# A change to a kernel

A Trainium2 kernel in Tile. Each change is traced through the code before it is run; then its result is given, and at the end why.

## The inputs

The reference program's inputs, by name, type and shape:

~~~text
L0_attn_x: float32 [32, 256, 128]
L0_attn_Wkqv: float32 [16, 128, 264]
L0_attn_bkqv: float32 [16, 264]
L0_attn_Wp: float32 [128, 128]
L0_attn_bp: float32 [128]
L0_ffn_gate_w: float32 [16, 128]
L0_ffn_e_bias: float32 [16]
L0_ffn_gate_proj: float32 [16, 64, 128]
L0_ffn_up_proj: float32 [16, 64, 128]
L0_ffn_down_proj: float32 [16, 128, 64]
L0_ffn_shared_gate_w: float32 [64, 128]
L0_ffn_shared_up_w: float32 [64, 128]
L0_ffn_shared_down_w: float32 [128, 64]
L1_attn_wq: float32 [128, 128]
L1_attn_wk: float32 [128, 128]
L1_attn_wv: float32 [128, 128]
L1_attn_wo: float32 [128, 128]
L1_ffn_w1: float32 [128, 512]
L1_ffn_b1: float32 [512]
L1_ffn_w2: float32 [512, 128]
L1_ffn_b2: float32 [128]
~~~

## The kernel

This version passes the check below. Parts that the changes do not touch are left out, as marked.

~~~python
import math
from contextlib import ExitStack
import concourse.bass as bass
import concourse.tile as tile
from concourse import mybir
from concourse._compat import with_exitstack
from concourse.masks import make_identity
F32 = mybir.dt.float32
BF16 = mybir.dt.bfloat16
AF = mybir.ActivationFunctionType
ALU = mybir.AluOpType
AX = mybir.AxisListType
PSUM = bass.MemoryType.PSUM
P = 128
B, N, D = 32, 256, 128
T = B * N
TG = 4
GT = TG * P
NG = T // GT
QUAD = 4
EPS = 1e-5
H = 16
DH = D // H
ROWS = 32
HG = P // ROWS
NHG = H // HG
NE, INTER = 16, 64
# ... lines 28 to 32 left out
class Net:
    def __init__(self, ctx, tc, w, out):
# ... lines 35 to 43 left out
        for g in range(NG):
            t = const.tile([P, TG, D], F32, name=f"x{g}")
            eng = nc.sync if g % 2 == 0 else nc.gpsimd
            eng.dma_start(out=t, in_=x[g * GT : (g + 1) * GT, :].rearrange("(t p) d -> p t d", p=P))
            self.xg.append(t)
# ... lines 49 to 58 left out
    def stats(self, pool, quad):
        nc = self.nc
        n = QUAD * TG
        mv = pool.tile([P, n, 2], F32, tag="mv", name=f"mv{quad}")
        for i in range(n):
            st = pool.tile([P, nc.vector.BN_STATS_DIM], F32, tag="st", bufs=4, name=f"st{quad}_{i}")
            nc.vector.bn_stats(st, self.xg[quad * QUAD + i // TG][:, i % TG, :])
            nc.vector.bn_aggr(mv[:, i, :], st)
        rstd = pool.tile([P, n], F32, tag="rstd", name=f"rstd{quad}")
        nc.scalar.activation(rstd, mv[:, :, 1], AF.Sqrt, bias=self.eps)
        nc.vector.reciprocal(rstd, rstd)
        return mv, rstd
    def normed(self, pool, psum, tag, g, mv, rstd, bufs=2):
        nc = self.nc
        xn = pool.tile([P, TG, D], F32, tag="xn", bufs=2, name=f"xn{g}")
        for t in range(TG):
            i = (g % QUAD) * TG + t
# ... lines 76 to 78 left out
        ps = psum.tile([P, GT], F32, tag=tag, name=f"xnT_ps{g}")
        for t in range(TG):
            nc.tensor.transpose(ps[:, t * P : (t + 1) * P], xn[:, t, :], self.ident)
        xT = pool.tile([P, GT], F32, tag="xT", bufs=bufs, name=f"xT{g}")
# ... lines 83 to 86 left out
        ps = psum.tile([P, TG, D], F32, tag=tag, name=f"y_ps{g}")
        for t in range(TG):
            nc.tensor.transpose(ps[:, t, :], yT[:, t * P : (t + 1) * P], self.ident)
        nc.vector.tensor_add(self.xg[g], ps, self.xg[g])
    def value_tiles(self, pool, n):
        nc = self.nc
        tiles = []
        for i in range(2):
            va = pool.tile([P, n, H, ROWS], F32, name=f"va{i}")
            nc.gpsimd.memset(va, 0.0)
            nc.gpsimd.memset(va[:, :, :, DH : DH + 1], 1.0)
            tiles.append(va)
        return tiles
    def causal_attention(self, prep):
        nc, tc = self.nc, self.tc
        scale = 1.0 / math.sqrt(D)
        with (
            tc.tile_pool(name="a0w", bufs=1) as wp,
            tc.tile_pool(name="a0", bufs=2) as pool,
            tc.tile_pool(name="a0ps", bufs=2, space=PSUM) as psum,
        ):
            w_v = wp.tile([P, D], F32, name="w_v")
            m_all = wp.tile([P, H, D], F32, name="m_all")
            m_bias = wp.tile([P, H], F32, name="m_bias")
            c_w = wp.tile([P, H], F32, name="c_w")
            c_0 = wp.tile([P, H], F32, name="c_0")
            bv, bp = self.load_row(wp, "bv"), self.load_row(wp, "bp")
            ones = wp.tile([P, P], F32, name="ones")
            nc.gpsimd.memset(ones, 1.0)
            mask = wp.tile([P, N], F32, name="mask")
            nc.gpsimd.memset(mask, 0.0)
            nc.gpsimd.affine_select(
                out=mask, in_=mask, pattern=[[-1, N]], compare_op=ALU.is_ge,
                fill=MASKED, base=P, channel_multiplier=1,
            )
            vas = self.value_tiles(wp, TG)
            w_p = self.load(wp, "wp")
            halves = []
            for i in range(2):
                half = [
                    pool.tile([P, HG, N], F32, tag=t, bufs=3, name=f"{n}{i}").rearrange("p h (l d) -> p (h l) d", l=2)
                    for t, n in (("p1", "wq"), ("pa", "wk"))
                ]
                for h in range(0, H // 2, HG):
                    for x, n, eng in zip(half, ("wq", "wk"), (nc.scalar, nc.sync)):
                        o = i * H // 2 + h
                        eng.dma_start(out=x[:, h : h + HG], in_=self.w[n][:, o : o + HG])
# ... lines 134 to 143 stand in the diff
            for h in range(H):
                wq, wk = (x[:, h % (H // 2)] for x in halves[h // (H // 2)])
                nc.tensor.matmul(vecs[:, 0, h : h + 1], wk, bq[:, h : h + 1], start=True, stop=True)
                nc.tensor.matmul(vecs[:, 1, h : h + 1], wq, bk[:, h : h + 1], start=True, stop=True)
            bb = wp.tile([P, H], F32, name="bb")
            nc.vector.tensor_mul(bb, bq, bk)
            nc.tensor.matmul(vecs[:, 2], ones, bb, start=True, stop=True)
            nc.vector.tensor_copy(m_bias, vecs[:, 0])
            nc.vector.tensor_copy(c_w, vecs[:, 1])
            nc.vector.tensor_copy(c_0, vecs[:, 2])
            stat = {}
            def statistics(g):
                q = g // QUAD
                if q not in stat:
                    stat[q] = [
                        pool.tile([P, QUAD * TG] + x, F32, tag=n, name=f"{n}{q}") for n, x in (("mv", [2]), ("rstd", []))
                    ]
                for t in range(TG):
                    st = pool.tile([P, nc.vector.BN_STATS_DIM], F32, tag="st", bufs=4, name=f"st{g}_{t}")
                    nc.vector.bn_stats(st, self.xg[g][:, t, :])
                    nc.vector.bn_aggr(stat[q][0][:, (g % QUAD) * TG + t, :], st)
            def deviations(q):
                mv, rstd = stat[q]
                nc.scalar.activation(rstd, mv[:, :, 1], AF.Sqrt, bias=self.eps)
                nc.vector.reciprocal(rstd, rstd)
            def normed(g):
                mv, rstd = stat[g // QUAD]
                xn = pool.tile([P, TG, D], F32, tag="xn", bufs=2, name=f"xn{g}")
                for t in range(TG):
                    i = (g % QUAD) * TG + t
                    nc.vector.tensor_scalar(
                        xn[:, t, :], self.xg[g][:, t, :], mv[:, i, 0:1], rstd[:, i : i + 1], ALU.subtract, ALU.mult
                    )
                nc.gpsimd.tensor_add(
                    self.xg[g], self.xg[g], bp.unsqueeze(1).to_broadcast([P, TG, D])
                )
# ... lines 180 to 193 stand in the diff
                    G["va"][:, :, :, 0:DH],
                    v_ps.rearrange("p t (h d) -> p t h d", h=H),
                    bv.rearrange("p (h d) -> p h d", h=H).unsqueeze(1).to_broadcast([P, TG, H, DH]),
# ... lines 197 to 203 stand in the diff
                nc.vector.tensor_add(cs, c_ps, c_0.unsqueeze(1).to_broadcast([P, TG, H]))
                nc.vector.tensor_scalar(cs, cs, scale, None, ALU.mult)
            def queries(G, hg, js):
                if js[0] == 0:
# ... lines 208 to 214 stand in the diff
                name = f"{G['g']}_{hg}_{i}"
                o = i * N
                xT = G["xT"]
                hs = slice(hg * HG, (hg + 1) * HG)
                lo = pool.tile([P, 2, HG], F32, tag="lo", bufs=3, name=f"lo_{name}")
                p0 = pool.tile([P, HG, P], F32, tag="p0", bufs=3, name=f"p0_{name}")
                p1 = pool.tile([P, HG, N], F32, tag="p1", bufs=3, name=f"p1_{name}")
                def masked(out, x, m, accum):
# ... lines 223 to 236 stand in the diff
                        )
                    for l in range(2):
                        masked(p1[:, j + l], s[:, l], mask, lo[:, 1, j + l : j + l + 1])
                    between[1 + j // 2]()
# ... lines 241 to 253 stand in the diff
                def first(j, copy):
                    ps = psum.tile([P, 2, N], F32, tag="pT", name=f"pa_ps_{name}_{j}")
                    for l in range(2):
                        nc.tensor.transpose(ps[:, l, 0:P], p0[:, j + l], self.ident)
                        nc.tensor.transpose(ps[:, l, P:], p1[:, j + l, 0:P], self.ident)
                    copy(pa[:, j : j + 2], ps)
                def second():
                    ps = psum.tile([P, HG, P], F32, tag="pT", name=f"pb_ps_{name}")
                    for j in range(HG):
                        nc.tensor.transpose(ps[:, j], p1[:, j, P:], self.ident)
                    nc.vector.tensor_copy(pb, ps)
                return (pa, pb), (lambda: first(0, nc.vector.tensor_copy), lambda: first(2, nc.scalar.copy), second)
            def mix(pair):
                G, hg = pair[0][:2]
                av = psum.tile([P, 2, N], F32, tag="av", bufs=1, name=f"av{G['g']}_{hg}")
                va = G["va"]
                for _, _, i, pa, pb in pair:
                    for k in range(2):
                        for j in range(HG):
                            nc.tensor.matmul(
                                av[j * ROWS : (j + 1) * ROWS, i, k * P :], va[:, 2 * i + k, hg * HG + j, :],
                                pb[:, j] if k else pa[:, j], start=k == 0, stop=k == 1,
                            )
                nc.scalar.copy(G["oT"][:, hg], av.rearrange("p i n -> p (i n)"))
            def divided(G, i):
# ... lines 279 to 285 stand in the diff
                            oT[:, hg, (2 * i + k) * P : (2 * i + k + 1) * P],
                            self.ident,
                        )
                    rs = pool.tile([P, H, 1], F32, tag="rs", name=f"rs{g}_{i}_{k}")
# ... lines 290 to 296 stand in the diff
                            sT_ps[:, (2 * i + k) * P : (2 * i + k + 1) * P],
                            G["sa", i][:, k].rearrange("p h d -> p (h d)"), self.ident,
                        )
# ... lines 300 to 306 stand in the diff
                nc.vector.tensor_add(x, pr, x)
            units = [(g, hg, i) for g in range(NG) for hg in range(NHG) for i in range(2)]
# ... lines 309 to 317 stand in the diff
            for q in range(1, NG // QUAD):
                at[q * QUAD * per - 8].append(lambda q=q: deviations(q))
            for g in range(NG - 1):
# ... lines 321 to 330 stand in the diff
                    queries(groups[later[0]], later[1], (2 * later[2], 2 * later[2] + 1))
                half, between = None, (lambda: None,) * 3
                if scored:
                    G, hg, i, p0, p1 = scored
                    turned, between = turn(f"{G['g']}_{hg}_{i}", p0, p1)
                    half = (G, hg, i, *turned)
# ... lines 337 to 343 stand in the diff
                if len(pair) == 2:
                    mix(pair)
                    pair.clear()
                if half:
                    pair.append(half)
                for f in at[n]:
# ... lines 350 to 355 stand in the diff
            deviations(0)
            normed(0)
            tokens(0)
            for js in ((0, 1), (2, 3)):
                queries(groups[0], 0, js)
            values(0)
            constants(0)
            scored = None
# ... lines 364 to 369 stand in the diff
            turned_back(G)
            projected(G)
    def routing_tiles(self, keep, dram):
        nc = self.nc
        ng = NE // NPG
        self.gate_w, self.e_bias = self.load(keep, "gate_w", nc.gpsimd), self.load_row(keep, "e_bias")
        self.before = {}
        for m in (NE, ng):
            self.before[m] = keep.tile([P, m, m], F32, name=f"before{m}")
            nc.gpsimd.memset(self.before[m], 1.0)
            nc.gpsimd.affine_select(
                out=self.before[m], in_=self.before[m], pattern=[[1, m], [-1, m]], compare_op=ALU.is_gt,
                fill=0.0, base=0, channel_multiplier=0,
            )
        self.xt = [dram.tile([P, GT], F32, name=f"xt{g}") for g in range(NG)]
        self.rows = [dram.tile([NE, GT], F32, name=f"rows{g}") for g in range(NG)]
# ... lines 386 to 392 stand in the diff
        groups = range(quad * QUAD, (quad + 1) * QUAD)
        def tile_of(name, shape):
            return pool.tile(shape, F32, tag=name, name=f"{name}{quad}")
        mv, rstd = tile_of("rmv", [P, n, 2]), tile_of("rrstd", [P, n])
        s, c = tile_of("score", [P, n, NE]), tile_of("choice", [P, n, NE])
        wt = tile_of("wt", [P, n, NE])
        def statistics(g):
            for t in range(TG):
                st = pool.tile([P, nc.vector.BN_STATS_DIM], F32, tag="rst", bufs=2, name=f"rst{g}_{t}")
                nc.vector.bn_stats(st, self.xg[g][:, t, :])
                nc.vector.bn_aggr(mv[:, (g % QUAD) * TG + t, :], st)
        def deviations():
            nc.scalar.activation(rstd, mv[:, :, 1], AF.Sqrt, bias=self.eps)
            nc.vector.reciprocal(rstd, rstd)
        parts = {}
        def normed(g):
            xn = parts["xn"] = pool.tile([P, TG, D], F32, tag="rxn", name=f"rxn{g}")
            for t in range(TG):
                i = (g % QUAD) * TG + t
                nc.gpsimd.tensor_scalar(
# ... lines 413 to 419 stand in the diff
            nc.scalar.copy(xT, ps)
# ... lines 421 to 427 stand in the diff
                )
            part = slice((g % QUAD) * TG, (g % QUAD + 1) * TG)
            nc.scalar.activation(s[:, part], logits, AF.Tanh, scale=0.5)
        def compare(part, x, m, out, name):
            k = part.stop - part.start
            a = x[:, part].unsqueeze(3).to_broadcast([P, k, m, m])
            b = x[:, part].unsqueeze(2).to_broadcast([P, k, m, m])
            gt = pool.tile([P, k, m, m], F32, tag=f"gt{m}", name=f"gt{name}")
            nc.vector.tensor_tensor(gt, b, a, ALU.is_gt)
            eq = pool.tile([P, k, m, m], F32, tag=f"eq{m}", name=f"eq{name}")
            nc.vector.tensor_tensor(eq, b, a, ALU.is_equal)
            nc.vector.tensor_mul(eq, eq, self.before[m].unsqueeze(1).to_broadcast([P, k, m, m]))
            nc.vector.tensor_add(gt, gt, eq)
            nc.vector.tensor_reduce(out[:, part], gt, AX.X, ALU.add)
        def best_groups():
            nc.vector.tensor_scalar(s, s, 0.5, 0.5, ALU.mult, ALU.add)
            nc.vector.tensor_add(c, s, self.e_bias.unsqueeze(1).to_broadcast([P, n, NE]))
            c4 = c.rearrange("p n (g e) -> p (n g) e", e=NPG)
            hi, lo = tile_of("rhi", [P, n * ng, 2]), tile_of("rlo", [P, n * ng, 2])
            nc.vector.tensor_tensor(hi, c4[:, :, 0:2], c4[:, :, 2:4], ALU.max)
            nc.vector.tensor_tensor(lo, c4[:, :, 0:2], c4[:, :, 2:4], ALU.min)
            best, nxt, lom = (tile_of(k, [P, n * ng, 1]) for k in ("best", "nxt", "lom"))
            nc.vector.tensor_tensor(best, hi[:, :, 0:1], hi[:, :, 1:2], ALU.max)
            nc.vector.tensor_tensor(nxt, hi[:, :, 0:1], hi[:, :, 1:2], ALU.min)
            nc.vector.tensor_tensor(lom, lo[:, :, 0:1], lo[:, :, 1:2], ALU.max)
            nc.vector.tensor_tensor(nxt, nxt, lom, ALU.max)
            nc.vector.tensor_add(best, best, nxt)
            rank = tile_of("rank_g", [P, n, ng])
            compare(slice(0, n), best.rearrange("p (n g) e -> p n (g e)", g=ng), ng, rank, f"g{quad}")
            kept = tile_of("kept", [P, n, ng])
            nc.vector.tensor_scalar(kept, rank, TOPK_GROUP - 0.5, None, ALU.is_lt)
            nc.vector.tensor_mul(
                c4, c4, kept.rearrange("p n g -> p (n g)").unsqueeze(2).to_broadcast([P, n * ng, NPG])
            )
        def weights(g):
            part = slice((g % QUAD) * TG, (g % QUAD + 1) * TG)
            rank = pool.tile([P, n, NE], F32, tag="rank", name=f"rank{g}")
            compare(part, c, NE, rank, f"e{g}")
            w = wt[:, part]
            nc.vector.scalar_tensor_tensor(w, rank[:, part], TOP_K - 0.5, s[:, part], ALU.is_lt, ALU.mult)
            tot = pool.tile([P, TG, 1], F32, tag="tot", name=f"tot{g}")
            nc.vector.tensor_reduce(tot, w, AX.X, ALU.add)
            nc.vector.tensor_scalar(tot, tot, 1e-20, None, ALU.add)
# ... lines 471 to 477 stand in the diff
            nc.scalar.copy(wT, ps)
            nc.sync.dma_start(out=self.rows[g], in_=wT)
        def each(f):
            return [lambda g=g: f(g) for g in groups]
        return [
            *each(statistics), deviations,
            *(lambda f=f, g=g: f(g) for g in groups for f in (normed, tokens, scored)), best_groups,
            *(lambda f=f, g=g: f(g) for g in groups for f in (weights, turned)),
        ]
    def survey_tiles(self, keep, dram):
        self.w_qkv, self.w_o = self.load(keep, "w_qkv", self.nc.sync), self.load(keep, "w_o", self.nc.sync)
        self.xc = [dram.tile([P, GT], F32, name=f"xc{g}") for g in range(NG)]
        self.rv = keep.tile([P, NG, TG], F32, name="rv")
        self.ra = keep.tile([P, NG, TG, 2, H], F32, name="ra")
        self.ends = keep.tile([P, 2, NG], F32, name="ends")
        self.flag = keep.tile([1, 1], mybir.dt.int32, name="flag")
    def survey(self, pool, psum, g):
        nc = self.nc
        mv = pool.tile([P, TG, 2], F32, tag="smv", name=f"smv{g}")
        xn = pool.tile([P, TG, D], F32, tag="sxn", bufs=1, name=f"sxn{g}")
        for t in range(TG):
            st = pool.tile([P, nc.vector.BN_STATS_DIM], F32, tag="sst", bufs=4, name=f"sst{g}_{t}")
            nc.vector.bn_stats(st, self.xg[g][:, t, :])
            nc.vector.bn_aggr(mv[:, t, :], st)
            nc.gpsimd.tensor_scalar(xn[:, t, :], self.xg[g][:, t, :], mv[:, t, 0:1], None, ALU.subtract)
        rv = self.rv[:, g]
        nc.vector.tensor_scalar(rv, mv[:, :, 1], EPS, None, ALU.add)
        nc.vector.reciprocal(rv, rv)
        ps = psum.tile([P, GT], F32, tag="w", name=f"xc_ps{g}")
        for t in range(TG):
            nc.tensor.transpose(ps[:, t * P : (t + 1) * P], xn[:, t, :], self.ident)
        xc = pool.tile([P, GT], F32, tag="sxc", name=f"sxc{g}")
        nc.scalar.copy(xc, ps)
        nc.sync.dma_start(out=self.xc[g], in_=xc)
        n2 = pool.tile([P, TG, 2 * H], F32, tag="sn2", name=f"sn2_{g}")
        for i in range(2):
            qk = psum.tile([P, 2, 2 * D], F32, tag="w", name=f"sqk{g}_{i}")
            for t in range(2):
                nc.tensor.matmul(
                    qk[:, t], xc[:, (2 * i + t) * P : (2 * i + t + 1) * P], self.w_qkv[:, 0 : 2 * D],
                    start=True, stop=True,
                )
            sq = pool.tile([P, 2, 2 * D], F32, tag="ssq", bufs=1, name=f"ssq{g}_{i}")
            nc.scalar.activation(sq, qk, AF.Square)
            nc.vector.tensor_reduce(
# ... lines 523 to 539 left out
        ps = psum.tile([1, P], F32, tag="w", name="flag_ps")
        nc.tensor.transpose(ps, least, self.ident)
        nc.vector.tensor_reduce(self.flag, ps, AX.X, ALU.min)
    def experts(self, prep):
        nc, tc = self.nc, self.tc
        NCH = NE * INTER // P
        w_g, w_u, w_d, s_g, s_u, s_d = (self.w_e[n] for n in ("w_g", "w_u", "w_d", "s_g", "s_u", "s_d"))
        with (
            tc.tile_pool(name="mo", bufs=2) as pool,
            tc.tile_pool(name="mops", bufs=2, space=PSUM) as psum,
        ):
            def fetched(g):
                xT = pool.tile([P, GT], F32, tag="xT", bufs=3, name=f"bxT{g}")
                nc.sync.dma_start(out=xT, in_=self.xt[g])
                wb = pool.tile([P, NCH, GT], F32, tag="wb", bufs=3, name=f"wb{g}")
# ... lines 555 to 562 left out
            pieces = self.preparation(NG // QUAD - 1, prep, psum, "w")
            ready = fetched(0)
            for g in range(NG):
                xT, wb = ready
                y_ps = psum.tile([P, GT], F32, tag="y", name=f"y_ps{g}")
                for c in range(NCH + 1):
# ... lines 569 to 575 left out
                    g_ps = psum.tile([P, GT], F32, tag="g", name=f"g_ps{g}_{c}")
                    nc.tensor.matmul(g_ps[:m, :], wg, xT, start=True, stop=True)
                    u_ps = psum.tile([P, GT], F32, tag="u", name=f"u_ps{g}_{c}")
                    nc.tensor.matmul(u_ps[:m, :], wu, xT, start=True, stop=True)
                    act = pool.tile([P, GT], F32, tag="act", bufs=3, name=f"act{g}_{c}")
# ... lines 581 to 585 left out
                    if c % 2 == 1 and pieces:
                        pieces.pop(0)()
                yT = pool.tile([P, GT], F32, tag="yT", name=f"yT{g}")
# ... lines 589 to 592 left out
    def queue_after(self, ins, last):
        if last is not None:
            self.tc.add_manual_dep(
                ins.ins, last.ins.name,
# ... lines 597 to 600 left out
    def hyperbolic_attention(self):
# ... lines 602 to 606 left out
        with (
            tc.tile_pool(name="a1w", bufs=1) as wp,
            tc.tile_pool(name="a1", bufs=2) as pool,
            tc.tile_pool(name="a1ps", bufs=2, space=PSUM) as psum,
        ):
# ... lines 612 to 614 left out
            for i in range(3):
                va = wp.tile([P, 2, H, ROWS], F32, name=f"va{i}")
                nc.gpsimd.memset(va, 0.0)
                nc.gpsimd.memset(va[:, :, :, DH : DH + 1], 1.0)
                vas.append(va)
            qa = wp.tile([P, 2, H, ROWS], F32, name="qa")
            nc.gpsimd.memset(qa, 0.0)
            nc.gpsimd.memset(qa[:, :, :, 9:10], 2.0)
            ka = wp.tile([P, 2, H, ROWS], F32, name="ka")
# ... lines 624 to 627 left out
            row_of = wp.tile([P, ROWS], F32, name="row_of")
# ... lines 629 to 633 left out
            def front(b, xT):
                o = (b % 2) * N
                qk = psum.tile([P, 2, 2, D], F32, tag="m", name=f"qk{b}")
                v_ps = psum.tile([P, 2, D], F32, tag="m", name=f"v1_ps{b}")
                for t in range(2):
                    xt = xT[:, o + t * P : o + (t + 1) * P]
                    nc.tensor.matmul(qk[:, t, :, :], xt, w_qkv[:, 0 : 2 * D], start=True, stop=True)
                    nc.tensor.matmul(v_ps[:, t, :], xt, w_qkv[:, 2 * D :], start=True, stop=True)
# ... lines 642 to 649 left out
                nc.scalar.copy(va[:, :, :, 0:DH], v_ps.rearrange("p t (h d) -> p t h d", h=H))
# ... lines 651 to 679 left out
            def turn(b):
                qA = pool.tile([P, NHG, N], F32, tag="qA", name=f"qA{b}")
                qB = pool.tile([P, NHG, N], F32, tag="qB", name=f"qB{b}")
                kT = pool.tile([P, NHG, N], F32, tag="kT", name=f"kT1_{b}")
                for x in (ka, qa):
                    for hg in range(0, NHG, 2):
                        ps = psum.tile([P, 2, N], F32, tag="m", name=f"T1_ps{b}_{hg}")
# ... lines 687 to 702 left out
            def pair(b, hg, j, rows_of, tt):
                qA, qB, kT = rows_of
                tiles = {
                    (part, i): psum.tile([P, 2, N], F32, tag="sc", bufs=6, name=f"sc{part}{b}_{hg}_{j + i}")
                    for part in "AB" for i in range(2)
                }
                for kc in range(2):
                    for part, q, r0 in (("A", qA, j), ("B", qB, (j + 2) % HG)):
                        for i in range(2):
                            rows = slice((r0 + i) * ROWS, (r0 + i + 1) * ROWS)
# ... lines 713 to 725 left out
            def mix(b, hg, c, va, oT):
                av = psum.tile([P, N], F32, tag="m", name=f"av1_{b}_{hg}")
                for kc in range(2):
                    for j in range(HG):
                        nc.tensor.matmul(
                            av[j * ROWS : (j + 1) * ROWS, :], va[:, kc, hg * HG + j, :], c[:, j, kc, :],
# ... lines 732 to 737 left out
            def merge(b, oT):
                g, t0 = b // 2, b % 2 * 2
                sa = pool.tile([P, 2, H, DH], F32, tag="sa", name=f"sa1_{b}")
                for k in range(2):
                    o_ps = psum.tile([P, H, ROWS], F32, tag="m", name=f"o1_ps{b}_{k}")
                    for hg in range(NHG):
                        nc.tensor.transpose(
                            o_ps[:, hg * HG : (hg + 1) * HG, :].rearrange("p h r -> p (h r)"),
# ... lines 746 to 748 left out
                    rs = pool.tile([P, H, 1], F32, tag="rs", name=f"rs1_{b}_{k}")
                    nc.vector.reciprocal(rs, o_ps[:, :, DH : DH + 1])
                    nc.vector.tensor_mul(sa[:, k], o_ps[:, :, 0:DH], rs.to_broadcast([P, H, DH]))
                sT_ps = psum.tile([P, N], F32, tag="m", name=f"sT1_ps{b}")
                for k in range(2):
                    nc.tensor.transpose(
                        sT_ps[:, k * P : (k + 1) * P], sa[:, k].rearrange("p h d -> p (h d)"), self.ident
                    )
                sT = pool.tile([P, N], F32, tag="sT", name=f"sT1_{b}")
                nc.scalar.copy(sT, sT_ps)
                pr = psum.tile([P, 2, D], F32, tag="m", name=f"pr1_{b}")
                for k in range(2):
                    nc.tensor.matmul(pr[:, k, :], sT[:, k * P : (k + 1) * P], w_o, start=True, stop=True)
                x = self.xg[g][:, t0 : t0 + 2, :]
                nc.vector.tensor_add(x, pr, x)
            acts = None
            def statistics(quad):
                nonlocal acts
                n = QUAD * TG
                mv = pool.tile([P, n, 2], F32, tag="mv", name=f"mv{quad}")
                for i in range(n):
                    st = pool.tile([P, nc.vector.BN_STATS_DIM], F32, tag="st", bufs=4, name=f"st{quad}_{i}")
                    nc.vector.bn_stats(st, self.xg[quad * QUAD + i // TG][:, i % TG, :])
                    nc.vector.bn_aggr(mv[:, i, :], st)
                rstd = pool.tile([P, n], F32, tag="rstd", name=f"rstd{quad}")
                acts = self.queue_after(nc.scalar.activation(rstd, mv[:, :, 1], AF.Sqrt, bias=self.eps), acts)
# ... lines 775 to 777 left out
            def begin(b):
                g = b // 2
                if b % 2 == 0:
                    xTs[g] = self.normed(pool, psum, "m", g, *stat)
# ... lines 782 to 785 left out
            last = None
            for b in range(B + 1):
                tts, vs = [], []
                if b + 1 < B and (b + 1) % (2 * QUAD) == 0:
                    stat = statistics((b + 1) // (2 * QUAD))
                if last:
                    ltt, lv = last
# ... lines 793 to 800 left out
                    oT = pool.tile([P, NHG, N], F32, tag="oT", bufs=1, name=f"oT1_{b - 1}")
                for hg in range(NHG):
                    if b < B:
                        tt = pool.tile([P, HG, 2, N], F32, tag="tt", bufs=5, name=f"tt{b}_{hg}")
                        for j in range(0, HG, 2):
                            pair(b, hg, j, rows_of, tt)
                        v = pool.tile([P, HG, 2, N], F32, tag="v", bufs=6, name=f"v{b}_{hg}")
                        nc.vector.scalar_tensor_tensor(v, tt, 2.0, tt, ALU.add, ALU.mult)
                        tts.append(tt)
                        vs.append(v)
                    if last:
                        c = lv[hg]
                        acts = self.queue_after(nc.scalar.activation(c, c, AF.Ln, bias=1.0), acts)
                        acts = self.queue_after(nc.scalar.activation(c, c, AF.Exp, scale=-1.0), acts)
# ... lines 815 to 819 left out
                if last:
                    merge(b - 1, oT)
                if b < B:
                    last = (tts, vs)
                    rows_of = next_rows if b + 1 < B else None
    def far_attention(self):
        nc, tc = self.nc, self.tc
        w_qkv, w_o = self.w_qkv, self.w_o
        with (
            tc.tile_pool(name="a2w", bufs=1) as wp,
            tc.tile_pool(name="a2", bufs=2) as pool,
            tc.tile_pool(name="a2ps", bufs=2, space=PSUM) as psum,
        ):
            vas = []
            for i in range(3):
                va = wp.tile([P, 2, H, ROWS], F32, name=f"fva{i}")
                nc.gpsimd.memset(va, 0.0)
                nc.gpsimd.memset(va[:, :, :, DH : DH + 1], 1.0)
                vas.append(va)
            qa = wp.tile([P, 2, H, ROWS], F32, name="fqa")
            ka = wp.tile([P, 2, H, ROWS], F32, name="fka")
# ... lines 841 to 845 left out
            def centred(g):
                xcs[g] = pool.tile([P, GT], F32, tag="xc", name=f"fxc{g}")
# ... lines 848 to 878 left out
            def values(b):
                g, ts = chunks(b)
                v_ps = psum.tile([P, 2, D], F32, tag="m", name=f"fv_ps{b}")
                for t in range(2):
                    i = ts.start + t
                    nc.tensor.matmul(
                        v_ps[:, t], xcs[g][:, i * P : (i + 1) * P], w_qkv[:, 2 * D :], start=True, stop=True
                    )
                def scaled_values():
                    for t in range(2):
                        nc.scalar.mul(
                            vas[b % 3][:, t, :, 0:DH], v_ps[:, t].rearrange("p (h d) -> p h d", h=H),
# ... lines 891 to 893 left out
            def turned(b, x, hg):
                ps = psum.tile([P, 2, N], F32, tag="m", name=f"fT_ps{b}_{hg}")
# ... lines 896 to 903 left out
            def row_tiles(b):
                return [pool.tile([P, NHG, N], F32, tag=t, name=f"f{t}{b}") for t in ("qT", "kT")]
            def scores(b, hg, rows_of):
                qT, kT = rows_of
                tiles = [psum.tile([P, 2, 2, N], F32, tag="sc", bufs=3, name=f"fs{b}_{hg}_{i}") for i in range(2)]
                for kc in range(2):
                    for j in range(HG):
                        rows = slice(j * ROWS, (j + 1) * ROWS)
                        nc.tensor.matmul(
                            tiles[j // 2][:, j % 2, kc], kT[rows, hg, kc * P : (kc + 1) * P], qT[rows, hg],
                            start=True, stop=True,
                        )
                return tiles
# ... lines 917 to 920 left out
            def mixed(b, hg, c):
                av = psum.tile([P, N], F32, tag="m", name=f"fav{b}_{hg}")
                va = vas[b % 3]
                for kc in range(2):
                    for j in range(HG):
                        nc.tensor.matmul(
                            av[j * ROWS : (j + 1) * ROWS, :], va[:, kc, hg * HG + j, :], c[:, j, kc, :],
# ... lines 928 to 930 left out
            def outputs(b, k, sa):
                o_ps = psum.tile([P, H, ROWS], F32, tag="m", name=f"fo_ps{b}_{k}")
                for hg in range(NHG):
                    nc.tensor.transpose(
                        o_ps[:, hg * HG : (hg + 1) * HG, :].rearrange("p h r -> p (h r)"),
# ... lines 936 to 938 left out
                def divided():
                    rs = pool.tile([P, H, 1], F32, tag="rs", name=f"frs{b}_{k}")
                    nc.vector.reciprocal(rs, o_ps[:, :, DH : DH + 1])
                    nc.vector.tensor_mul(sa[:, k], o_ps[:, :, 0:DH], rs.to_broadcast([P, H, DH]))
                return divided
            def turned_outputs(b, sa, sT):
                ps = psum.tile([P, N], F32, tag="m", name=f"fsT_ps{b}")
# ... lines 946 to 950 left out
            def projected(b, sT):
                g, ts = chunks(b)
                pr = psum.tile([P, 2, D], F32, tag="m", name=f"fpr{b}")
                for k in range(2):
                    nc.tensor.matmul(pr[:, k, :], sT[:, k * P : (k + 1) * P], w_o, start=True, stop=True)
                x = self.xg[g][:, ts, :]
                return lambda: nc.vector.tensor_add(x, pr, x)
            def root(who, i):
                if who:
                    nc.scalar.activation(who[1][i], who[1][i], AF.Sqrt, scale=-4.0)
            def log(who, i):
                if who:
                    nc.scalar.activation(who[1][i], who[1][i], AF.Ln, bias=1.0)
            def power(who, i):
                if who:
                    nc.scalar.activation(who[1][i], who[1][i], AF.Exp, scale=-1.0)
# ... lines 967 to 976 left out
            def run():
                scaled(0, queries_keys(0), cos[0])
                last_rows(0)
                values(0)()
# ... lines 981 to 985 left out
                tiles = scores(0, 0, next_rows)
                pv = pp = None
                for b in range(B + 2):
# ... lines 989 to 992 left out
                    if pv:
                        oTs[pv[2]] = pool.tile([P, NHG, N], F32, tag="oT", name=f"foT{pv[2]}")
                    if pp:
                        sa = pool.tile([P, 2, H, DH], F32, tag="sa", name=f"fsa{pp[2]}")
                        sT = pool.tile([P, N], F32, tag="sT", name=f"fsT{pp[2]}")
                    if b % 2 == 0 and b + 2 < B:
                        centred(b // 2 + 1)
                    def first(s):
                        if now:
                            tts.append(pool.tile([P, HG, 2, N], F32, tag="tt", bufs=6, name=f"ft{b}_{s}"))
                            vs.append(pool.tile([P, HG, 2, N], F32, tag="v", bufs=7, name=f"fv{b}_{s}"))
                            clamped(tiles[0], tts[s], vs[s], 0)
                    def second(s):
                        nonlocal tiles
                        if now:
                            old = tiles
                            if s + 1 < NHG:
                                tiles = scores(b, s + 1, rows_of)
                            elif ahead is not None:
                                tiles = scores(ahead, 0, next_rows)
# ... lines 1013 to 1038 left out
                    if ahead is not None:
                        values(ahead)()
# ... lines 1041 to 1069 left out
                    if pp:
                        projected(pp[2], sT)()
# ... lines 1072 to 1079 left out
    def feed_forward(self):
        nc, tc = self.nc, self.tc
        NCH = WIDTH // P
        with (
            tc.tile_pool(name="ffw", bufs=1) as wp,
            tc.tile_pool(name="ff", bufs=2) as pool,
            tc.tile_pool(name="ffps", bufs=2, space=PSUM) as psum,
        ):
            w1, b1, w2, b2 = (self.load(wp, n) for n in ("w1", "b1", "w2", "b2"))
            for g in range(NG):
                if g % QUAD == 0:
                    mv, rstd = self.stats(pool, g // QUAD)
                xT = self.normed(pool, psum, "m", g, mv, rstd)
                y_ps = psum.tile([P, GT], F32, tag="y", name=f"f_ps{g}")
                for c in range(NCH):
                    h_ps = psum.tile([P, GT], F32, tag="h", bufs=3, name=f"h_ps{g}_{c}")
                    nc.tensor.matmul(h_ps, w1[:, c * P : (c + 1) * P], xT, start=True, stop=True)
                    h = pool.tile([P, GT], F32, tag="h", bufs=3, name=f"h{g}_{c}")
                    nc.scalar.activation(h, h_ps, AF.Relu, bias=b1[:, c : c + 1])
                    nc.tensor.matmul(y_ps, w2[:, c, :], h, start=c == 0, stop=c == NCH - 1)
                yT = pool.tile([P, GT], F32, tag="yT", name=f"fT{g}")
# ... lines 1101 to 1103 left out
    def store(self, g):
        self.nc.sync.dma_start(
            out=self.out[g * GT : (g + 1) * GT, :].rearrange("(t p) d -> p t d", p=P), in_=self.xg[g]
        )
@with_exitstack
def tile_net(ctx: ExitStack, tc: tile.TileContext, w: dict[str, bass.AP], out: bass.AP):
    net = Net(ctx, tc, w, out)
    with (
        tc.tile_pool(name="keep", bufs=1) as keep,
        tc.tile_pool(name="keepdr", bufs=1, space=bass.MemoryType.DRAM) as dram,
    ):
        with tc.tile_pool(name="ew", bufs=1) as ew, tc.tile_pool(name="prep", bufs=1) as prep:
            net.routing_tiles(ew, dram)
            net.causal_attention(prep)
            net.expert_weights(ew)
            net.survey_tiles(keep, dram)
            net.experts(prep)
# ... lines 1121 to 1126 left out
def arrays_of(**a):
# ... lines 1128 to 1130 left out
    laid = {
# ... lines 1132 to 1141 left out
        "e_bias": a["L0_ffn_e_bias"].reshape(1, NE),
        "w_g": a["L0_ffn_gate_proj"].reshape(NE * INTER, D).T,
        "w_u": a["L0_ffn_up_proj"].reshape(NE * INTER, D).T,
# ... lines 1145 to 1156 left out
def kernel(**inputs):
# ... lines 1158 to 1169 left out
    return r.results[0]["out"].reshape(B, N, D)
~~~

## The check

Each version is built for the chip and then run in the instruction-level simulator with its race detector on. The run must end, and the outputs must be finite and agree with the reference within bounds. A version can fail by a data race, a semaphore race, a deadlock, NaN or inf, wrong values, a read of memory that it has not written, or a refusal by the build. The simulator fills memory that was never written with NaN and refuses most reads of bytes that still belong to an earlier tile. Tile gives a tile its slot at its first write; tiles of one tag take their slots in the order in which the code first writes them, while other ready work may be reordered; a deadlock over slots is found when the kernel is built.

## Change 1, to the kernel above

~~~diff
--- before.py
+++ after.py
@@ -134,10 +134,10 @@
                 halves.append(half)
             bk, bq = self.load(wp, "bk"), self.load(wp, "bq")
             nc.scalar.dma_start(out=w_v, in_=self.w["wv"])
-            vecs = psum.tile([P, 3, H], F32, tag="pj", name="vecs")
+            vecs = psum.tile([P, 3, H], F32, tag="pj", bufs=3, name="vecs")
             for h in range(0, H, HG):
                 wq, wk = (x[:, h % (H // 2) : h % (H // 2) + HG] for x in halves[h // (H // 2)])
-                ps = psum.tile([P, HG, D], F32, tag="s", bufs=3, name=f"m_ps{h}")
+                ps = psum.tile([P, HG, D], F32, tag="s", name=f"m_ps{h}")
                 for j in range(HG):
                     nc.tensor.matmul(ps[:, j], wq[:, j], wk[:, j], start=True, stop=True)
                 nc.scalar.copy(m_all[:, h : h + HG], ps)
@@ -180,14 +180,14 @@
                 oT = pool.tile([P, NHG, GT], F32, tag="oT", name=f"oT{g}")
                 groups[g] = {"g": g, "xn": xn, "va": vas[g % 2], "oT": oT}
             def tokens(g):
-                ps = psum.tile([P, GT], F32, tag="pj", name=f"xnT_ps{g}")
+                ps = psum.tile([P, GT], F32, tag="pj", bufs=3, name=f"xnT_ps{g}")
                 for t in range(TG):
                     nc.tensor.transpose(ps[:, t * P : (t + 1) * P], groups[g]["xn"][:, t, :], self.ident)
                 xT = groups[g]["xT"] = pool.tile([P, GT], F32, tag="xT", name=f"xT{g}")
                 nc.scalar.copy(xT, ps)
             def values(g):
                 G = groups[g]
-                v_ps = psum.tile([P, TG, D], F32, tag="pj", name=f"v_ps{g}")
+                v_ps = psum.tile([P, TG, D], F32, tag="pj", bufs=3, name=f"v_ps{g}")
                 for t in range(TG):
                     nc.tensor.matmul(v_ps[:, t, :], G["xT"][:, t * P : (t + 1) * P], w_v, start=True, stop=True)
                 nc.vector.tensor_add(
@@ -197,7 +197,7 @@
                 )
             def constants(g):
                 G = groups[g]
-                c_ps = psum.tile([P, TG, H], F32, tag="pj", name=f"c_ps{g}")
+                c_ps = psum.tile([P, TG, H], F32, tag="pj", bufs=3, name=f"c_ps{g}")
                 for t in range(TG):
                     nc.tensor.matmul(c_ps[:, t, :], G["xT"][:, t * P : (t + 1) * P], c_w, start=True, stop=True)
                 cs = G["cs"] = pool.tile([P, TG, H], F32, tag="cs", name=f"cs{g}")
@@ -208,7 +208,7 @@
                     tTs[G["g"], hg] = pool.tile([P, HG, GT], F32, tag="tT", bufs=3, name=f"tT{G['g']}_{hg}")
                 for j in js:
                     h = hg * HG + j
-                    ps = psum.tile([P, GT], F32, tag="pj", name=f"t_ps{G['g']}_{h}")
+                    ps = psum.tile([P, GT], F32, tag="pj", bufs=3, name=f"t_ps{G['g']}_{h}")
                     nc.tensor.matmul(ps, m_all[:, h], G["xT"], start=True, stop=True)
                     nc.scalar.activation(tTs[G["g"], hg][:, j], ps, AF.Identity, bias=m_bias[:, h : h + 1])
             def scores(G, hg, i, tT, between):
@@ -223,14 +223,14 @@
                     nc.vector.tensor_tensor_reduce(
                         out=out, in0=x, in1=m, scale=-scale, scalar=3e38, op0=ALU.add, op1=ALU.min, accum_out=accum
                     )
-                s0 = psum.tile([P, HG, P], F32, tag="s", bufs=3, name=f"s0_{name}")
+                s0 = psum.tile([P, HG, P], F32, tag="s", name=f"s0_{name}")
                 for j in range(HG):
                     nc.tensor.matmul(s0[:, j], tT[:, j, o : o + P], xT[:, o : o + P], start=True, stop=True)
                 for j in range(HG):
                     masked(p0[:, j], s0[:, j], mask[:, P:], lo[:, 0, j : j + 1])
                 between[0]()
                 for j in range(0, HG, 2):
-                    s = psum.tile([P, 2, N], F32, tag="s", bufs=3, name=f"s1_{name}_{j}")
+                    s = psum.tile([P, 2, N], F32, tag="s", name=f"s1_{name}_{j}")
                     for l in range(2):
                         nc.tensor.matmul(
                             s[:, l], tT[:, j + l, o + P : o + N], xT[:, o : o + N], start=True, stop=True
@@ -241,13 +241,14 @@
                 cs = G["cs"][:, 2 * i : 2 * i + 2, hs]
                 nc.vector.tensor_sub(lo, lo, cs)
                 nc.vector.tensor_add(lo, lo, cs)
-                for j in range(0, HG, 2):
-                    for p, c in ((p0, 0), (p1, 1)):
-                        for l in (j, j + 1):
-                            nc.scalar.activation(
-                                p[:, l], p[:, l], AF.Exp, bias=lo[:, c, l : l + 1], scale=-1.0
-                            )
-                return p0, p1
+                def exponentials():
+                    for j in range(0, HG, 2):
+                        for p, c in ((p0, 0), (p1, 1)):
+                            for l in (j, j + 1):
+                                nc.scalar.activation(
+                                    p[:, l], p[:, l], AF.Exp, bias=lo[:, c, l : l + 1], scale=-1.0
+                                )
+                return (p0, p1), exponentials
             def turn(name, p0, p1):
                 pa = pool.tile([P, HG, N], F32, tag="pa", bufs=3, name=f"pa_{name}")
                 pb = pool.tile([P, HG, P], F32, tag="pb", bufs=3, name=f"pb_{name}")
@@ -279,7 +280,7 @@
                 g, oT = G["g"], G["oT"]
                 sa = G["sa", i] = pool.tile([P, 2, H, DH], F32, tag="sa", name=f"sa{g}_{i}")
                 for k in range(2):
-                    o_ps = psum.tile([P, H, ROWS], F32, tag="pj", name=f"o_ps{g}_{i}_{k}")
+                    o_ps = psum.tile([P, H, ROWS], F32, tag="pj", bufs=3, name=f"o_ps{g}_{i}_{k}")
                     for hg in range(NHG):
                         nc.tensor.transpose(
                             o_ps[:, hg * HG : (hg + 1) * HG, :].rearrange("p h r -> p (h r)"),
@@ -290,7 +291,7 @@
                     nc.vector.reciprocal(rs, o_ps[:, :, DH : DH + 1])
                     nc.vector.tensor_mul(sa[:, k], o_ps[:, :, 0:DH], rs.to_broadcast([P, H, DH]))
             def turned_back(G):
-                sT_ps = psum.tile([P, GT], F32, tag="pj", name=f"sT_ps{G['g']}")
+                sT_ps = psum.tile([P, GT], F32, tag="pj", bufs=3, name=f"sT_ps{G['g']}")
                 for i in range(2):
                     for k in range(2):
                         nc.tensor.transpose(
@@ -300,7 +301,7 @@
                 sT = G["sT"] = pool.tile([P, GT], F32, tag="sT", bufs=1, name=f"sT{G['g']}")
                 nc.scalar.copy(sT, sT_ps)
             def projected(G):
-                pr = psum.tile([P, TG, D], F32, tag="pj", name=f"pr{G['g']}")
+                pr = psum.tile([P, TG, D], F32, tag="pj", bufs=3, name=f"pr{G['g']}")
                 for t in range(TG):
                     nc.tensor.matmul(pr[:, t, :], G["sT"][:, t * P : (t + 1) * P], w_p, start=True, stop=True)
                 x = self.xg[G["g"]]
@@ -309,9 +310,9 @@
             per = NHG * 2
             last = len(units)
             groups, tTs, pieces, pair = {}, {}, [], []
-            at = [[] for _ in range(last + 2)]
+            at = [[] for _ in range(last + 4)]
             for g in range(1, NG):
-                for f, n in ((normed, 7), (tokens, 6), (values, 4), (constants, 2)):
+                for f, n in ((normed, 7), (tokens, 6), (values, 2), (constants, 2)):
                     at[g * per - n].append(lambda f=f, g=g: f(g))
             for g in range(QUAD, NG):
                 at[g // QUAD * QUAD * per - 12 + g % QUAD].append(lambda g=g: statistics(g))
@@ -321,10 +322,10 @@
                 n = (g + 1) * per
                 at[n + 2].append(lambda g=g: divided(groups[g], 0))
                 at[n + 4].append(lambda g=g: divided(groups[g], 1))
-                at[n + 6].append(lambda g=g: turned_back(groups[g]))
-                at[n + 8].append(lambda g=g: projected(groups[g]))
+                at[n + 8].append(lambda g=g: turned_back(groups[g]))
+                at[n + 10].append(lambda g=g: projected(groups[g]))
                 if (g + 1) % QUAD == 0:
-                    at[n + 8].append(lambda g=g: pieces.extend(self.preparation(g // QUAD, prep, psum, "pj")))
+                    at[n + 10].append(lambda g=g: pieces.extend(self.preparation(g // QUAD, prep, psum, "pj", 3)))
             def step(n, scored):
                 later = units[n + 2] if n + 2 < last else None
                 if later:
@@ -337,7 +338,8 @@
                 new = None
                 if n < last:
                     g, hg, i = units[n]
-                    new = (groups[g], hg, i, *scores(groups[g], hg, i, tTs[g, hg], between))
+                    ps, exponentials = scores(groups[g], hg, i, tTs[g, hg], between)
+                    new = (groups[g], hg, i, *ps)
                 else:
                     for f in between:
                         f()
@@ -350,6 +352,8 @@
                     f()
                 if pieces:
                     pieces.pop(0)()
+                if n < last:
+                    exponentials()
                 return new
             for g in range(QUAD):
                 statistics(g)
@@ -364,6 +368,8 @@
             with tc.manual_schedule(engines={mybir.EngineType.PE}):
                 for n in range(last + 2):
                     scored = step(n, scored)
+                for f in at[last + 2] + pieces:
+                    f()
             G = groups[NG - 1]
             for i in range(2):
                 divided(G, i)
@@ -386,7 +392,7 @@
     def expert_weights(self, keep):
         eng = self.nc.gpsimd
         self.w_e = {n: self.load(keep, n, eng) for n in ("w_g", "w_u", "w_d", "s_g", "s_u", "s_d")}
-    def preparation(self, quad, pool, psum, tag):
+    def preparation(self, quad, pool, psum, tag, bufs=2):
         nc = self.nc
         n = QUAD * TG
         ng = NE // NPG
@@ -413,7 +419,7 @@
                     xn[:, t, :], self.xg[g][:, t, :], mv[:, i, 0:1], rstd[:, i : i + 1], ALU.subtract, ALU.mult
                 )
         def tokens(g):
-            ps = psum.tile([P, GT], F32, tag=tag, name=f"rxT_ps{g}")
+            ps = psum.tile([P, GT], F32, tag=tag, bufs=bufs, name=f"rxT_ps{g}")
             for t in range(TG):
                 nc.tensor.transpose(ps[:, t * P : (t + 1) * P], parts["xn"][:, t, :], self.ident)
             xT = parts["xT"] = pool.tile([P, GT], F32, tag="rxT", name=f"rxT{g}")
@@ -421,7 +427,7 @@
             nc.sync.dma_start(out=self.xt[g], in_=xT)
         def scored(g):
             xT = parts["xT"]
-            logits = psum.tile([P, TG, NE], F32, tag=tag, name=f"logits{g}")
+            logits = psum.tile([P, TG, NE], F32, tag=tag, bufs=bufs, name=f"logits{g}")
             for t in range(TG):
                 nc.tensor.matmul(
                     logits[:, t, :], xT[:, t * P : (t + 1) * P], self.gate_w, start=True, stop=True
@@ -471,7 +477,7 @@
             nc.vector.reciprocal(tot, tot)
             nc.vector.scalar_tensor_tensor(w, w, SCALING, tot.to_broadcast([P, TG, NE]), ALU.mult, ALU.mult)
         def turned(g):
-            ps = psum.tile([NE, GT], F32, tag=tag, name=f"wT_ps{g}")
+            ps = psum.tile([NE, GT], F32, tag=tag, bufs=bufs, name=f"wT_ps{g}")
             for t in range(TG):
                 nc.tensor.transpose(ps[:, t * P : (t + 1) * P], wt[:, (g % QUAD) * TG + t, :], self.ident)
             wT = pool.tile([NE, GT], F32, tag="wT", name=f"wT{g}")
~~~

### Trace

1. The hunks, in order.
 - `vecs`: tag `pj` gains `bufs=3`; `m_ps` drops `bufs=3` on tag `s`, so the pool default of 2 holds.
 - `tokens`, `values`, `constants`, `queries`: `pj`, `bufs=3`.
 - `scores`: `s0`, `s1` take tag `s` at the default of 2; the Exp loop becomes a closure `exponentials`, and the return value is `(p0, p1), exponentials`.
 - `divided`, `turned_back`, `projected`: `pj`, `bufs=3`.
 - `at` grows to `last + 4`; `values` moves from offset 4 to 2; `turned_back` from n+6 to n+8; `projected` and the router preparation from n+8 to n+10, with an extra argument 3.
 - `step`: unpacks the new return value, and calls `exponentials()` last.
 - After the step loop: `for f in at[last + 2] + pieces: f()`, still inside the manual PE block.
 - `preparation`: new parameter `bufs=2`, used by `rxT_ps`, `logits`, `wT_ps`.

2. PSUM space. Every tile of the causal pool is at most one bank: `[P, GT]` is 512 fp32 = 2048 bytes, `[P, 2, N]` and `[P, HG, P]` likewise. Before: `pj` 2 + `s` 3 + `pT` 2 + `av` 1 = 8. After: 3 + 2 + 2 + 1 = 8. The Trainium skill gives 8 banks of 2 KiB per partition in its PSUM page, so the pool fits exactly. Is any `pj` site left with 2? `vecs`, `xnT_ps`, `v_ps`, `c_ps`, `t_ps`, `o_ps`, `sT_ps`, `pr` and the three in `preparation` all carry 3. In `experts` the call is `self.preparation(NG // QUAD - 1, prep, psum, "w")`, which takes `bufs=2`: `y`, `g`, `u`, `w` at 2 each are 8. Closed.

3. Can `s` with two slots stall the in-order PE for ever? In one step the order is s0, `between[0]`, s1_0, `between[1]`, s1_2, `between[2]`. s1_2 takes the slot of s0, freed by the four `masked(p0[:, j], s0[:, j], ...)`. Those need p0 and lo slots, held three deep: p0 of unit n needs unit n-3's p0, last read by `nc.tensor.transpose(ps[:, l, 0:P], p0[:, j + l], ...)` in step n-2, and lo of n-3 is last read by `exponentials` of n-3. All are earlier than the waiting matmul. The next s0 needs s1_0's masks. No edge points forward, so there is no cycle.

4. Deferred Exp. `exponentials` closes over that call's own `p0`, `p1`, `lo`, so each step's closure names its own tiles. Who reads the results? `turn` in step n+1, called through `scored`, built as `new = (groups[g], hg, i, *ps)` with five members, and unpacked by `G, hg, i, p0, p1 = scored`. The Exp calls of step n are traced at the end of step n, before step n+1's transposes, so read-after-write is seen in program order. In steps 128 and 129 `exponentials` is not bound, but the call is guarded by `if n < last:`. Unit 127's Exps are traced in step 127, and its turn is in step 128. No stale read.

5. Do those Exps, traced after mix, `at[n]` and a piece, wait on something that waits on them? They read lo and p0/p1, all produced by DVE from this step's matmuls. The PE work of `at[n]` and the piece does not read this unit's Exp output: mix reads `pa`, `pb` of earlier units, and `divided` reads oT. No cycle follows, and Activation is not among `engines={mybir.EngineType.PE}`.

6. The step table. NHG is 4, `per` is 8, units number 16·4·2 = 128, `last` is 128, `at` has indices 0..131. The largest index is for g = 14: n = 120, n + 10 = 130 = `last + 2`, in bounds. The loop `range(last + 2)` runs 0..129, so `at[130]`, which holds `projected(14)`, would be missed but for the new loop that calls it. Index 131 is empty.

7. Pieces. One preparation gives 4 statistics, 1 deviations, 12 of normed/tokens/scored, 1 best_groups, 8 of weights/turned: 26. They are appended at g = 3, 7, 11, that is steps 42, 74, 106. The pop comes after `for f in at[n]`, so steps 42..67 and 74..99 consume two batches. From 106 to 129 there are 24 pops, leaving 2: `weights(11)` and `turned(11)`. Are they lost? `at[last + 2] + pieces` calls both, in order. The tail writes `self.rows[11]` before `experts` reads it. Within at[106], `projected(11)` is appended before the extension, so the router's statistics read a finished `xg`. Closed.

8. `values` moved to offset 2. For g = 1 it runs at step 6, with `constants` after it. First reader of va: units 8 and 9 are appended in steps 9 and 10, so mix runs at step 11. Overwrite hazard: `vas[g % 2]` is shared with g-2. For g = 2, values runs at step 14, and group 0's last mix (units 6, 7 appended in steps 7, 8) runs at step 9. `cs` is needed by scores in step 8 and is traced at step 6. xT is produced by `tokens` at step 2; `queries` for unit 8 runs at step 6, before `values`, and reads the same xT. Order holds.

9. Later `turned_back` and `projected`. For g = 0, n = 8: `divided` at 10 and 12, `turned_back` at 16, `projected` at 18. `sa` is two deep by default: the next `sa` is first written at 18, after the transposes at 16 freed the first. `sT` has `bufs=1`: sT0 is last read by the matmuls at 18, sT1 is written at 24. oT is two deep: oT2 is first written at step 19, oT0 is last read at 12. The last group comes after the loop: sa15 needs sa14, freed at step 128; sT15 needs `projected(14)`, called in the tail before. `projected` still adds to `xg` after `normed` added bp.

10. `pj` order and three slots. Each tile is written by PE and freed by one ACT or DVE consumer traced just behind it. Could such a consumer be blocked by a slot? `rxT` is one deep: the copy of `tokens(g+1)` needs `scored(g)`'s matmuls, an earlier piece, plus the DMA to `self.xt[g]`. `tT` is three deep: tT at unit n+2 needs a tile two pairs older, whose scores are past. xT of g+1, written at 8g+2, needs xT of g-1, whose last scores were in step 8g-1. No wait on later PE work. `vecs` stays live across the setup matmuls only, and its three copies are traced before `tokens(0)`.

11. Operands. No new instruction kind appears; Exp runs SBUF to SBUF with a `[P, 1]` bias as before. Distinct live tiles are each in their own bank, within one tile Tile serializes two engines that share its bank, and reuse of a bank waits for the release. SBUF is unchanged.

12. Weighing: the riskiest new access is the late Exp on p0/p1 against the transposes of the next step, closed by `exponentials()` standing before `return new`. The leftover pieces and `projected(14)` are closed by `for f in at[last + 2] + pieces`. The bank sum is exactly 8. No fault is found; the forecast is a pass, with the scheduler's slot handling at three `pj` and two `s` the only residual doubt.

Verdict before the run: it passes the check (chance of passing: 90 in 100).

### Result

The version passed the check.

## Why change 1 passed

A near version produced NaN or inf:

~~~text
NonfiniteError: rows11_145 has 262144 nan elements, 100%
~~~

From that version to this one:

~~~diff
--- before.py
+++ after.py
@@ -369,4 +369,6 @@
                 for n in range(last + 2):
                     scored = step(n, scored)
+                for f in at[last + 2] + pieces:
+                    f()
             G = groups[NG - 1]
             for i in range(2):
~~~

The change could most easily have lost work at the end of the step loop. The third `preparation` is added at `at[n + 10]` for g = 11, step 96 + 10 = 106. It gives 4 + 1 + 12 + 1 + 8 = 26 pieces. One is popped per step, and steps 106 to 129 pop 24. The last two in the returned list are `weights(11)` and `turned(11)`. `projected(14)` sits at 120 + 10 = 130, and `range(last + 2)` ends at 129. `for f in at[last + 2] + pieces:` runs all three, still before `experts`.

The near version lacks only that loop. `turned(11)` holds `nc.sync.dma_start(out=self.rows[g], in_=wT)`, so `self.rows[11]` is never written, and the message names `rows11_145`, 100% NaN. The rule comes from the check's statement that never-written memory is NaN. A `rows` tile has 16 × 512 = 8192 elements; 262144 is 32 times that, likely a broadcast read into `wb`, whose lines are left out. The missing `projected(14)` would likely also have left group 14 without its attention output (not run).

The closure for Exp is safe too: `exponentials()` stands before `return new`, and `turn` reads p0 and p1 one step later.

On a chip. No chip run of this version is shown, and a pass in the simulator leaves that open.

The trace in hindsight. The forecast was right. Step 7 decided it, with step 6: 24 pops of 26, leaving `weights(11)` and `turned(11)`, and `at[130]` reached only by the new loop. The near run confirms the rows[11] half; the `projected(14)` half is shown by the code, not by a run.

Step 10 has two false phrases. "freed by one ACT or DVE consumer" does not hold for `o_ps`, which `reciprocal` and `tensor_mul` both read, nor for `vecs`, which three copies read; these are all DVE reads traced before the slot is needed again, so the finding stands. The other is "tT at unit n+2 needs a tile two pairs older". With `bufs=3` it is three pairs older, units n-4 and n-3; their scores are past in step n, so its conclusion stands.

The pass settles the doubt left in step 12 over slots at three `pj` and two `s`: the build found no deadlock. Two points rest in part on left-out lines: the read of `self.rows` in `experts` (step 7), and the sum of 8 banks there (step 2), which counts the printed tags.

To carry over. When queued work in an unrolled pipeline is moved later, recount the pieces popped and the largest scheduled index against the loop's last step, and check that whatever is left is run before its outputs are read.
